# A change to a kernel

A Trainium2 kernel in Tile. Each change is traced through the code before it is run; then its result is given, and at the end why.

## The inputs

The reference program's inputs, by name, type and shape:

~~~text
x: float32 [1, 128, 512]
ctx_2048: float32 [1, 12544, 512]
L0_xattn_q_w: float32 [512, 512]
L0_xattn_q_b: float32 [512]
L0_xattn_k_w: float32 [512, 512]
L0_xattn_k_b: float32 [512]
L0_xattn_v_w: float32 [512, 512]
L0_xattn_v_b: float32 [512]
L0_xattn_k_img_w: float32 [512, 512]
L0_xattn_k_img_b: float32 [512]
L0_xattn_v_img_w: float32 [512, 512]
L0_xattn_v_img_b: float32 [512]
L0_xattn_o_w: float32 [512, 512]
L0_xattn_o_b: float32 [512]
L0_xattn_norm_q_w: float32 [512]
L0_xattn_norm_k_w: float32 [512]
L0_xattn_norm_k_img_w: float32 [512]
L0_attn_wq_codes: float32 [512, 2048]
L0_attn_wq_scales: float32 [16, 2048]
L0_attn_bq: float32 [2048]
L0_attn_wk_codes: float32 [512, 2048]
L0_attn_wk_scales: float32 [16, 2048]
L0_attn_bk: float32 [2048]
L0_attn_wv_codes: float32 [512, 2048]
L0_attn_wv_scales: float32 [16, 2048]
L0_attn_bv: float32 [2048]
L0_attn_wo_codes: float32 [2048, 512]
L0_attn_wo_scales: float32 [64, 512]
L0_attn_bo: float32 [512]
L0_ffn_gate_w: float32 [32, 512]
L0_ffn_gate_bias: float32 [32]
L0_ffn_w1: float32 [32, 512, 256]
L0_ffn_w2: float32 [32, 256, 512]
L0_ffn_w3: float32 [32, 512, 256]
L0_ffn_shared_gate: float32 [512, 512]
L0_ffn_shared_up: float32 [512, 512]
L0_ffn_shared_down: float32 [512, 512]
~~~

## The kernel

This version passes the check below. Parts that the changes do not touch are left out, as marked.

~~~python
import math
from contextlib import ExitStack
import concourse.bass as bass
import concourse.tile as tile
from concourse import mybir
from concourse._compat import with_exitstack
from concourse.masks import make_identity
FP = mybir.dt.float32
AF = mybir.ActivationFunctionType
ALU = mybir.AluOpType
AX = mybir.AxisListType
PSUM = bass.MemoryType.PSUM
P = 128
D = 512
NC = D // P
XH, XHD = 16, 32
IMG = 257
CHUNK = 512
# ... lines 19 to 21 left out
GH = 2
NG = SH // GH
GW = GH * SHD
# ... lines 25 to 30 left out
def general_block(ctx: ExitStack, tc: tile.TileContext, a: dict, out: bass.AP):
# ... lines 32 to 34 left out
    small = ctx.enter_context(tc.tile_pool(name="small", bufs=3))
    aw = ctx.enter_context(tc.tile_pool(name="aw", bufs=2))
    ps_a = ctx.enter_context(tc.tile_pool(name="ps_a", bufs=3, space=PSUM))
    ps_o = ctx.enter_context(tc.tile_pool(name="ps_o", bufs=1, space=PSUM))
    def bank(name, shape=(P, 512)):
        return ps_a.tile(list(shape), FP, tag="a", name=name)
# ... lines 41 to 48 left out
    def inv_sqrt(dst, src):
        m, n = src.shape
        nc.gpsimd.tensor_tensor(dst, src, neghalf[:m, :n], op=ALU.pow)
# ... lines 52 to 68 left out
        for nm in "qkv":
# ... lines 70 to 80 left out
    with ExitStack() as xs:
        ps_s = xs.enter_context(tc.tile_pool(name="ps_x", bufs=1, space=PSUM))
        wp = xs.enter_context(tc.tile_pool(name="xw", bufs=4))
        xc = xs.enter_context(tc.tile_pool(name="xc", bufs=1))
        rowp = xs.enter_context(tc.tile_pool(name="rowp", bufs=2))
        blk = xs.enter_context(tc.tile_pool(name="blk", bufs=2))
        krp = xs.enter_context(tc.tile_pool(name="krp", bufs=3))
        wide = xs.enter_context(tc.tile_pool(name="wide", bufs=3))
        vp_ = xs.enter_context(tc.tile_pool(name="vp_", bufs=5))
        spill = xs.enter_context(tc.tile_pool(name="spill", bufs=1, space=bass.MemoryType.DRAM))
        def load_w(nm):
            t = wp.tile([P, NC, D], FP, tag="w", name=f"w_{nm}")
            nc.sync.dma_start(out=t, in_=a[nm])
            return t
# ... lines 95 to 107 left out
        blocks, tiles = [], []
        m = -(-IMG // 3)
        blocks.append(("img", 0, IMG, [(o, min(m, IMG - o)) for o in range(0, IMG, m)]))
        for l0 in range(IMG, n_ctx, CHUNK):
            n = min(CHUNK, n_ctx - l0)
            blocks.append(("txt", l0, n, [(o, min(P, n - o)) for o in range(0, n, P)]))
        for b, (part, _, _, ts) in enumerate(blocks):
            for j, (o, m) in enumerate(ts):
                tiles.append((b, part, o, m))
        NB, NT = len(blocks), len(tiles)
        firsts = {"img": 0, "txt": len(blocks[0][3])}
        lasts = {"img": firsts["txt"] - 1, "txt": NT - 1}
        widest = {"img": blocks[0][3][0][1], "txt": P}
        tile0 = [0]
        for blk_ in blocks:
            tile0.append(tile0[-1] + len(blk_[3]))
        def row_groups(ts):
            got = []
# ... lines 126 to 131 left out
        ctx_sb, kraw, kdram = {}, {}, {}
        def load_ctx(b, again=""):
            _, l0, n, _ = blocks[b]
            t = blk.tile([P, NC, CHUNK], FP, tag="ctx", name=f"ctx{again}_{b}")
            nc.sync.dma_start(
                out=t[:, :, :n],
                in_=a["ctxT"][:, l0 : l0 + n].rearrange("(c p) l -> p c l", p=P),
            )
            ctx_sb[b] = t
        kw, vw, kb, vb = {}, {}, {}, {}
        qw = load_w("q_w")
# ... lines 143 to 163 left out
        nc.scalar.activation(qsq, q, AF.Square, accum_out=qss)
# ... lines 165 to 168 left out
        qn = xc.tile([P, D], FP, tag="qn", name="qn")
        nc.vector.scalar_tensor_tensor(qn, q, qr, nqw, ALU.mult, ALU.mult)
        qT = {}
        for part in ("img", "txt"):
# ... lines 173 to 179 left out
        sq = {}
        rinv = xc.tile([P, NT], FP, tag="rinv", name="rinv")
        def keys(b, o):
            part, _, n, _ = blocks[b]
            if o == 0:
                kraw[b] = krp.tile([P, NC, CHUNK], FP, tag="kraw", name=f"kraw_{b}")
                sq[b] = wide.tile([P, NC, CHUNK], FP, tag="wide", name=f"sq_{b}")
            kp = bank(f"kp_{b}_{o}")
            for c in range(NC):
                nc.tensor.matmul(
                    kp[:, :n],
                    lhsT=kw[part][:, c, o * P : (o + 1) * P],
                    rhs=ctx_sb[b][:, c, :n],
                    start=(c == 0),
                    stop=(c == NC - 1),
                )
            bias = kb[part][:, o : o + 1]
            nc.scalar.activation(kraw[b][:, o, :n], kp[:, :n], AF.Identity, bias=bias)
            nc.scalar.activation(sq[b][:, o, :n], kp[:, :n], AF.Square, bias=bias)
            if o == NC - 1:
                for w in (2, 1):
                    nc.gpsimd.tensor_tensor(
                        sq[b][:, :w, :n], sq[b][:, :w, :n], sq[b][:, w : 2 * w, :n], op=ALU.add
                    )
                kdram[b] = spill.tile([P, NC, n], FP, tag=f"kd_{b}", name=f"kd_{b}")
                nc.sync.dma_start(out=kdram[b], in_=kraw[b][:, :, :n])
        def key_norms(b):
            ts = blocks[b][3]
            sp = bank(f"ssq_{b}")
            for j, (o, m) in enumerate(ts):
                nc.tensor.matmul(
                    sp[:m, j : j + 1],
                    lhsT=sq[b][:, 0, o : o + m],
                    rhs=ones[:, 0:1],
                    start=True,
                    stop=True,
                )
            ms = small.tile([P, 4], FP, tag="ms", name=f"ms_{b}")
            for j0, j1, m in row_groups(ts):
                nc.vector.tensor_scalar(
                    ms[:m, j0:j1], sp[:m, j0:j1], 1.0 / D, 1e-6, ALU.mult, ALU.add
                )
                inv_sqrt(rinv[:m, tile0[b] + j0 : tile0[b] + j1], ms[:m, j0:j1])
        def scores(t, which):
            b, part, o, m = tiles[t]
            s = ps_s.tile([P, 4, CHUNK], FP, tag="s", name=f"s{which}_{t}")
            for g in range(NC):
                for i in range(4):
                    rows = slice(i * XHD, (i + 1) * XHD)
                    nc.tensor.matmul(
                        s[:m, i, g * P : (g + 1) * P],
                        lhsT=kraw[b][rows, g, o : o + m],
                        rhs=qT[part][rows, g, :],
                        start=True,
                        stop=True,
                    )
            return s
        mx, m_bc = {}, {}
        def largest(t):
            b, part, o, m = tiles[t]
            s = scores(t, "a")
            if t == firsts[part]:
                mx[part] = xc.tile([P, 4, CHUNK], FP, tag=f"mx_{part}", name=f"mx_{part}")
                nc.vector.tensor_scalar(mx[part][:m], s[:m], rinv[:m, t : t + 1], None, ALU.mult)
            else:
                nc.vector.scalar_tensor_tensor(
                    mx[part][:m], s[:m], rinv[:m, t : t + 1], mx[part][:m], ALU.mult, ALU.max
                )
        def query_max(part):
# ... lines 249 to 255 left out
            qm = small.tile([P, XH], FP, tag="qm", name=f"qm_{part}")
            nc.vector.tensor_reduce(qm, tp[:, :, :w], AX.X, ALU.max)
            dg = wide.tile([P, XH, P], FP, tag="wide", name=f"dg_{part}")
# ... lines 259 to 264 left out
            bp = ps_s.tile([P, 4, CHUNK], FP, tag="s", name=f"mb_{part}")
# ... lines 266 to 273 left out
            m_bc[part] = xc.tile([P, 4, CHUNK], FP, tag=f"mb_{part}", name=f"mb_{part}")
            nc.scalar.copy(m_bc[part], bp)
        vv = {}
        def values(t):
            b, part, o, m = tiles[t]
            vv[t] = vp_.tile([P, D], FP, tag="v", name=f"v_{t}")
            vp = bank(f"vp_{t}")
            for c in range(NC):
                nc.tensor.matmul(
                    vp[:m, :],
                    lhsT=ctx_sb[b][:, c, o : o + m],
                    rhs=vw[part][:, c, :],
                    start=(c == 0),
                    stop=(c == NC - 1),
                )
            nc.scalar.copy(vv[t][:m, :], vp[:m, :])
        LAG = 6
        slots = [(b, o) for b in range(NB) for o in range(NC)]
# ... lines 292 to 321 left out
        def load_keys(b):
            n = blocks[b][2]
            kraw[b] = krp.tile([P, NC, CHUNK], FP, tag="kraw", name=f"kback_{b}")
            nc.sync.dma_start(out=kraw[b][:, :, :n], in_=kdram[b])
        lsum, avp = {}, {}
        def weights(t):
            b, part, o, m = tiles[t]
            s = scores(t, "b")
            p = wide.tile([P, 4, CHUNK], FP, tag="wide", name=f"p_{t}")
            nc.vector.scalar_tensor_tensor(
                p[:m], s[:m], rinv[:m, t : t + 1], m_bc[part][:m], ALU.mult, ALU.subtract
            )
            nc.scalar.activation(p[:m], p[:m], AF.Exp)
            if t == firsts[part]:
                lsum[part] = xc.tile([P, 4, CHUNK], FP, tag=f"mx_{part}", name=f"l_{part}")
                nc.gpsimd.tensor_copy(lsum[part][:m], p[:m])
            else:
                nc.gpsimd.tensor_tensor(lsum[part][:m], lsum[part][:m], p[:m], op=ALU.add)
            return p
        def weigh(t, p):
            b, part, o, m = tiles[t]
            if t == firsts[part]:
                avp[part] = ps_o.tile([P, NC, P], FP, tag="o", name=f"av_{part}")
            for g in range(NC):
                for i in range(4):
                    hd = 4 * g + i
                    nc.tensor.matmul(
                        avp[part][i * XHD : (i + 1) * XHD, g, :],
                        lhsT=vv[t][:m, hd * XHD : (hd + 1) * XHD],
                        rhs=p[:m, i, g * P : (g + 1) * P],
                        start=(t == firsts[part] and g == 0),
                        stop=(t == lasts[part] and g == NC - 1),
                        skip_group_check=True,
                    )
        attT = {}
        def finish(part):
            w = widest[part]
            lp = bank(f"lsum_{part}")
# ... lines 360 to 382 left out
        ow = load_w("o_w")
# ... lines 384 to 404 left out
        nc.vector.tensor_tensor(att, attT["txt"], attT["img"], ALU.add)
# ... lines 406 to 410 left out
    ps_s = ctx.enter_context(tc.tile_pool(name="ps_s", bufs=2, space=PSUM))
# ... lines 412 to 442 left out
    for nm in ("shared_gate", "shared_up", "shared_down"):
# ... lines 444 to 455 left out
    def project(g):
        w = groups.pop(g)
        for nm in "qkv":
# ... lines 459 to 461 left out
        got = []
        for nm in "qk":
# ... lines 464 to 474 left out
            for k in range(GH):
                hd = g * GH + k
# ... lines 477 to 485 left out
        vp = bank(f"svp_{g}", (P, GW))
        for c in range(NC):
            nc.tensor.matmul(
                vp, lhsT=hT2[:, c, :], rhs=w["v"][0][:, c, :], start=(c == 0), stop=(c == NC - 1)
# ... lines 490 to 492 left out
        return (*got, v)
    def attend(g, qt, kt, v):
# ... lines 495 to 497 left out
        nm = small.tile([P, GH], FP, tag="snm", name=f"snm_{g}")
        nc.vector.tensor_reduce(nm, s, AX.X, ALU.max, negate=True)
        p = sa2.tile([P, GH, P], FP, tag="sp", name=f"sp_{g}")
        l = small.tile([P, GH], FP, tag="sl", name=f"sl_{g}")
        for k in range(GH):
            nc.scalar.activation(
                p[:, k, :], s[:, k, :], AF.Exp, bias=nm[:, k : k + 1], accum_out=l[:, k : k + 1]
            )
        rl = small.tile([P, GH], FP, tag="srl", name=f"srl_{g}")
        nc.vector.reciprocal(rl, l)
        tp = bank(f"spt_{g}", (P, GH, P))
# ... lines 509 to 511 left out
        nc.scalar.copy(pt, tp)
        o = bank(f"so_{g}", (P, GH, SHD))
# ... lines 514 to 518 left out
        for k in range(GH):
            hd = g * GH + k
            nc.vector.tensor_scalar(
                ao[:, :, hd * nb : (hd + 1) * nb, :].rearrange("s j b i -> s b j i"),
# ... lines 523 to 528 left out
    for g in range(NG):
        got = project(g)
# ... lines 531 to 540 left out
        if pending is not None:
            attend(*pending)
        pending = (g, *got)
# ... lines 544 to 561 left out
    before = sa.tile([P, E, E], FP, tag="before", name="before")
# ... lines 563 to 572 left out
    def top(t, n, k, name):
# ... lines 574 to 581 left out
        rank = small.tile([P, n], FP, tag=f"rank{n}", name=f"rank_{name}")
        nc.vector.tensor_reduce(rank, gt, AX.X, ALU.add)
        sel = small.tile([P, n], FP, tag=f"sel{n}", name=f"sel_{name}")
        nc.vector.tensor_scalar(sel, rank, float(k), None, ALU.is_lt)
        return sel
    lp = bank("gate_ps")
    for c in range(NC):
        nc.tensor.matmul(
            lp[:, :E], lhsT=hT3[:, c, :], rhs=gw[:, c, :], start=(c == 0), stop=(c == NC - 1)
        )
    prob = sa.tile([P, E], FP, tag="prob", name="prob")
    nc.scalar.activation(prob, lp[:, :E], AF.Sigmoid)
# ... lines 594 to 611 left out
    wsum = small.tile([P, 1], FP, tag="wsum", name="wsum")
    nc.vector.tensor_reduce(wsum, gate, AX.X, ALU.add)
    nc.vector.tensor_scalar(wsum, wsum, 1e-20, None, ALU.add)
    winv = small.tile([P, 1], FP, tag="winv", name="winv")
# ... lines 616 to 618 left out
    sp = ps_s.tile([P, 2, D], FP, tag="s", name="shared_ps")
    for k, nm in enumerate(("shared_gate", "shared_up")):
        for c in range(NC):
            nc.tensor.matmul(
                sp[:, k, :], lhsT=hT3[:, c, :], rhs=shared[nm][:, c, :], start=(c == 0), stop=(c == NC - 1)
            )
    ssig = sa.tile([P, D], FP, tag="ssig", name="ssig")
    nc.scalar.activation(ssig, sp[:, 0, :], AF.Sigmoid)
    nc.vector.tensor_tensor(ssig, ssig, sp[:, 0, :], ALU.mult)
    nc.vector.tensor_tensor(ssig, ssig, sp[:, 1, :], ALU.mult)
    sT = sa.tile([P, NC, P], FP, tag="sT", name="sT")
    def expert_up(e):
        w13, _ = experts[e]
# ... lines 632 to 642 left out
    def expert_down(e, hg):
        _, w2 = experts.pop(e)
        tp = bank(f"hgt_{e}", (P, 2, P))
# ... lines 646 to 648 left out
        nc.scalar.copy(ht, tp)
# ... lines 650 to 665 left out
    expert_down(*pending)
    res = sa.tile([P, D], FP, tag="res", name="res")
    nc.vector.tensor_tensor(res, acc, x2, ALU.add)
    nc.sync.dma_start(out=out, in_=res)
@with_exitstack
def fast_block(ctx: ExitStack, tc: tile.TileContext, a: dict, out: bass.AP, amiss: bass.AP):
    nc = tc.nc
# ... lines 673 to 679 stand in the diff
        return ps_a.tile(list(shape), FP, tag="a", name=name)
    x0 = const.tile([P, D], FP, tag="x0", name="x0")
    nc.sync.dma_start(out=x0, in_=a["x"])
    ident = const.tile([P, P], FP, tag="ident", name="ident")
    make_identity(nc, ident)
    ones = const.tile([P, P], FP, tag="ones", name="ones")
    nc.gpsimd.memset(ones, 1.0)
    neghalf = const.tile([P, 4], FP, tag="neghalf", name="neghalf")
    nc.gpsimd.memset(neghalf, -0.5)
    def inv_sqrt(dst, src):
        m, n = src.shape
        nc.gpsimd.tensor_tensor(dst, src, neghalf[:m, :n], op=ALU.pow)
    def layernorm(dst, src, name):
        st = small.tile([P, 6], FP, tag="ln_st", name=f"st_{name}")
        nc.vector.bn_stats(st, src)
        mv = small.tile([P, 2], FP, tag="ln_mv", name=f"mv_{name}")
        nc.vector.bn_aggr(mv, st)
        ve = small.tile([P, 1], FP, tag="ln_ve", name=f"ve_{name}")
        nc.vector.tensor_scalar(ve, mv[:, 1:2], 1e-5, None, ALU.add)
        rs = small.tile([P, 1], FP, tag="ln_rs", name=f"rs_{name}")
        inv_sqrt(rs, ve)
        return nc.vector.tensor_scalar(dst, src, mv[:, 0:1], rs, ALU.subtract, ALU.mult)
    def transpose4(dst, src, name):
        t = bank(f"tp_{name}", (P, NC, P))
        for c in range(NC):
            nc.tensor.transpose(t[:, c, :], src[:, c * P : (c + 1) * P], ident)
        nc.vector.tensor_copy(dst, t)
    def load_group(g):
        w = {}
        for nm in "qkv":
            t = aw.tile([P, 4, GW], FP, tag=f"w{nm}", name=f"w{nm}_{g}")
            nc.sync.dma_start(out=t, in_=a[f"w{nm}_codes"][g])
            s = aw.tile([P, GW], FP, tag=f"s{nm}", name=f"s{nm}_{g}")
# ... lines 713 to 715 left out
            )
            w[nm] = (t, s)
        return w
    groups = {}
    x1 = const.tile([P, D], FP, tag="x1", name="x1")
    x0ob = const.tile([P, D], FP, tag="x0ob", name="x0ob")
# ... lines 722 to 737 stand in the diff
            t = xc.tile([P, NC], FP, tag=f"col_{nm}", name=f"col_{nm}")
            src = a[nm]
            if len(src.shape) == 1:
                with nc.allow_non_contiguous_dma(reason="a column per chunk of 128 channels"):
                    nc.sync.dma_start(out=t, in_=src.rearrange("(c p) -> p c", p=P))
            else:
                nc.sync.dma_start(out=t, in_=src)
            return t
        blocks, tiles = [], []
        m = -(-IMG // 3)
        blocks.append(("img", 0, IMG, [(o, min(m, IMG - o)) for o in range(0, IMG, m)]))
        for l0 in range(IMG, n_ctx, CHUNK):
            n = min(CHUNK, n_ctx - l0)
            blocks.append(("txt", l0, n, [(o, min(P, n - o)) for o in range(0, n, P)]))
        for b, (part, _, _, ts) in enumerate(blocks):
            for o, m in ts:
                tiles.append((b, part, o, m))
        NB, NT = len(blocks), len(tiles)
        firsts = {"img": 0, "txt": len(blocks[0][3])}
        lasts = {"img": firsts["txt"] - 1, "txt": NT - 1}
        widest = {"img": blocks[0][3][0][1], "txt": P}
        tile0 = [0]
        for blk_ in blocks:
            tile0.append(tile0[-1] + len(blk_[3]))
        def row_groups(ts):
            got = []
            for j, (_, m) in enumerate(ts):
                if got and got[-1][2] == m:
                    got[-1][1] = j + 1
                else:
# ... lines 768 to 826 stand in the diff
                    lhsT=sq[b][:, 0, o : o + m],
                    rhs=ones[:, 0:1],
# ... lines 829 to 840 stand in the diff
            s = ps_s.tile([P, 4, CHUNK], FP, tag="s", name=f"s{which}_{t}")
            for g in range(NC):
                for i in range(4):
                    rows = slice(i * XHD, (i + 1) * XHD)
                    nc.tensor.matmul(
                        s[:m, i, g * P : (g + 1) * P],
                        lhsT=kraw[b][rows, g, o : o + m],
                        rhs=qT[part][rows, g, :],
                        start=True,
                        stop=True,
                    )
            return s
        mx, m_bc, qm = {}, {}, {}
        def largest(t, s):
# ... lines 855 to 861 stand in the diff
            else:
                nc.vector.scalar_tensor_tensor(
                    mx[part][:m], s[:m], rinv[:m, t : t + 1], mx[part][:m], ALU.mult, ALU.max
                )
        def query_max(part, name):
            w = widest[part]
            tp = ps_s.tile([P, XH, P], FP, tag="s", name=f"mt_{name}")
            flat = mx[part].rearrange("p i c -> p (i c)")
            for hd in range(XH):
                nc.tensor.transpose(
                    tp[:, hd, :w], flat[:w, hd * P : (hd + 1) * P], ident[:w, :w]
                )
# ... lines 874 to 882 stand in the diff
                bp = bank(f"mbp_{name}_{i}")
                nc.tensor.matmul(
                    bp,
                    lhsT=ones,
                    rhs=dg[:, 4 * i : 4 * i + 4, :].rearrange("p h q -> p (h q)"),
# ... lines 888 to 921 stand in the diff
            nc.scalar.activation(p[:m], p[:m], AF.Exp)
            return p, s
        def weigh(t, p, first, last):
            b, part, o, m = tiles[t]
            for g in range(NC):
                for i in range(4):
# ... lines 928 to 934 stand in the diff
                        skip_group_check=True,
                    )
        def add_up(lp, p, m, first, last):
            for i in range(4):
                nc.tensor.matmul(
                    lp[i * XHD : (i + 1) * XHD, :],
                    lhsT=ones[:m, :XHD],
                    rhs=p[:m, i, :],
                    start=first,
                    stop=last,
# ... lines 945 to 951 stand in the diff
        transpose4(hT, h, "hx")
        qp = bank("q_ps")
        for c in range(NC):
            nc.tensor.matmul(qp, lhsT=hT[:, c, :], rhs=qw[:, c, :], start=(c == 0), stop=(c == NC - 1))
        q = rowp.tile([P, D], FP, tag="h", name="q")
        nc.vector.tensor_tensor(q, qp, qb, ALU.add)
        qsq = rowp.tile([P, D], FP, tag="h", name="qsq")
        qss = small.tile([P, 1], FP, tag="qss", name="qss")
        nc.scalar.activation(qsq, q, AF.Square, accum_out=qss)
        qms = small.tile([P, 1], FP, tag="qms", name="qms")
# ... lines 962 to 970 stand in the diff
                qk, qn, 1.0 / math.sqrt(XHD), nk[part], ALU.mult, ALU.mult
# ... lines 972 to 1001 stand in the diff
        for t in range(tile0[1] + 1):
            nxt = weights(t) if t < tile0[1] else None
            if got is not None:
                k, m = t - 1, tiles[t - 1][3]
                if lp is None:
                    lp = bank("l_img")
# ... lines 1008 to 1013 stand in the diff
        nc.vector.tensor_tensor(
            att_img.rearrange("p g q -> p (g q)"),
            avp["img"].rearrange("p g q -> p (g q)"),
            rl,
            ALU.mult,
        )
        vbs = small.tile([P, NC], FP, tag="vbs", name="vbs")
        nc.gpsimd.tensor_tensor(vbs, vb["img"], vb["txt"], op=ALU.add)
# ... lines 1022 to 1035 stand in the diff
        UP_TO_DATE = (2, 6)
        lsum = xc.tile([P, 4, CHUNK], FP, tag="ls", name="ls")
        def into_sums(t, p, first):
            m = tiles[t][3]
            if first:
                nc.gpsimd.tensor_copy(lsum[:m], p[:m])
            else:
                nc.gpsimd.tensor_tensor(lsum[:m], lsum[:m], p[:m], op=ALU.add)
        def open_epoch(name):
            avp["txt"] = ps_o.tile([P, NC, P], FP, tag="o", name=f"av_{name}")
            if "av" in kept:
                nc.tensor.matmul(
                    avp["txt"].rearrange("p g q -> p (g q)"),
                    lhsT=ident,
                    rhs=kept["av"],
                    start=True,
                    stop=False,
                    skip_group_check=True,
                )
        def add_kept(lp):
            if "l" in kept:
                nc.tensor.matmul(
                    lp, lhsT=ident, rhs=kept["l"], start=True, stop=False, skip_group_check=True
# ... lines 1059 to 1083 stand in the diff
                pend = None
# ... lines 1085 to 1114 stand in the diff
                groups[1] = load_group(1)
        k, p = pend
        lpt = bank("lpt")
        first = add_kept(lpt)
        add_up(lpt, lsum, P, first, False)
        add_up(lpt, p, tiles[k][3], False, True)
        weigh(k, p, False, True)
        rl = rowp.tile([P, D], FP, tag="h", name="rl_txt")
        att = xc.tile([P, NC, P], FP, tag="hT", name="attT")
        op = bank("o_ps")
        for c in range(NC):
            cs = slice(c * P, (c + 1) * P)
            nc.vector.reciprocal(rl[:, cs], lpt[:, cs])
            nc.vector.tensor_tensor(att[:, c, :], avp["txt"][:, c, :], rl[:, cs], ALU.mult)
            nc.vector.tensor_tensor(att[:, c, :], att[:, c, :], att_img[:, c, :], ALU.add)
            nc.tensor.matmul(op, lhsT=att[:, c, :], rhs=ow[:, c, :], start=(c == 0), stop=(c == NC - 1))
        nc.vector.tensor_tensor(x1, op, x0ob, ALU.add)
        q_new = query_max("txt", "end")
        ex = small.tile([P, XH], FP, tag="ex", name="ex_end")
        nc.vector.tensor_tensor(ex, q_new, qm["txt"], ALU.subtract)
        nc.vector.tensor_tensor(over, over, ex, ALU.max)
    ps_s = ctx.enter_context(tc.tile_pool(name="ps_s", bufs=2, space=PSUM))
    sa = ctx.enter_context(tc.tile_pool(name="sa", bufs=1))
    sa2 = ctx.enter_context(tc.tile_pool(name="sa2", bufs=2))
    ew = ctx.enter_context(tc.tile_pool(name="ew", bufs=WBUFS))
    ffp = ctx.enter_context(tc.tile_pool(name="ffp", bufs=2))
# ... lines 1141 to 1167 left out
    for nm in ("shared_gate", "shared_up", "shared_down"):
# ... lines 1169 to 1180 left out
    def project(g):
        w = groups.pop(g)
        for nm in "qkv":
# ... lines 1184 to 1186 left out
        got = []
        for nm in "qk":
            pp = bank(f"{nm}p_{g}", (P, GH, P))
# ... lines 1190 to 1199 left out
            for k in range(GH):
                hd = g * GH + k
                if nm == "q":
                    nc.vector.tensor_scalar(
                        t[:, k, :], pp[:, k, :], bq[:, hd : hd + 1], qscale, ALU.add, ALU.mult
                    )
                else:
                    nc.scalar.activation(
                        t[:, k, :], pp[:, k, :], AF.Identity, bias=bk[:, hd : hd + 1]
                    )
            got.append(t)
        vp = bank(f"svp_{g}", (P, GW))
        for c in range(NC):
            nc.tensor.matmul(
                vp, lhsT=hT2[:, c, :], rhs=w["v"][0][:, c, :], start=(c == 0), stop=(c == NC - 1)
            )
        v = sa2.tile([P, GW], FP, tag="sv", name=f"sv_{g}")
        nc.vector.tensor_tensor(v, vp, bv[:, g * GW : (g + 1) * GW], ALU.add)
        return (*got, v)
    def attend(g, qt, kt, v):
# ... lines 1220 to 1222 left out
        nm = small.tile([P, GH], FP, tag="snm", name=f"snm_{g}")
        nc.vector.tensor_reduce(nm, s, AX.X, ALU.max, negate=True)
        p = sa2.tile([P, GH, P], FP, tag="sp", name=f"sp_{g}")
        l = small.tile([P, GH], FP, tag="sl", name=f"sl_{g}")
        for k in range(GH):
            nc.scalar.activation(
                p[:, k, :], s[:, k, :], AF.Exp, bias=nm[:, k : k + 1], accum_out=l[:, k : k + 1]
            )
        rl = small.tile([P, GH], FP, tag="srl", name=f"srl_{g}")
        nc.vector.reciprocal(rl, l)
        tp = bank(f"spt_{g}", (P, GH, P))
# ... lines 1234 to 1236 left out
        nc.scalar.copy(pt, tp)
        o = bank(f"so_{g}", (P, GH, SHD))
# ... lines 1239 to 1243 left out
        for k in range(GH):
            hd = g * GH + k
            nc.vector.tensor_scalar(
                ao[:, :, hd * nb : (hd + 1) * nb, :].rearrange("s j b i -> s b j i"),
# ... lines 1248 to 1253 left out
    for g in range(NG):
        got = project(g)
# ... lines 1256 to 1265 left out
        if pending is not None:
            attend(*pending)
        pending = (g, *got)
# ... lines 1269 to 1282 left out
    top_over = small.tile([P, 1], FP, tag="top_over", name="top_over")
    nc.vector.tensor_reduce(top_over, over, AX.X, ALU.max)
    far = small.tile([P, 1], FP, tag="far", name="far")
    nc.vector.tensor_scalar(far, top_over, FAR, None, ALU.is_gt)
    n_far = bank("n_far")
# ... lines 1288 to 1293 left out
    before = sa.tile([P, E, E], FP, tag="before", name="before")
# ... lines 1295 to 1318 left out
    lp = bank("gate_ps")
# ... lines 1320 to 1350 left out
    sp = ps_s.tile([P, 2, D], FP, tag="s", name="shared_ps")
    for k, nm in enumerate(("shared_gate", "shared_up")):
# ... lines 1353 to 1361 left out
    def expert_up(e):
        w13, _ = experts[e]
# ... lines 1364 to 1374 left out
    def expert_down(e, hg):
        _, w2 = experts.pop(e)
# ... lines 1377 to 1401 left out
def tile_block(tc: tile.TileContext, a: dict, out: bass.AP):
    nc = tc.nc
    with tc.tile_pool(name="guard", bufs=1) as gp:
# ... lines 1405 to 1421 left out
    for nm in ("q_w", "k_w", "v_w", "k_img_w", "v_img_w", "o_w"):
        a[nm] = _rows(i[x_ + nm].T)
    for nm in ("q_b", "v_b", "v_img_b", "o_b", "norm_q_w", "norm_k_w", "norm_k_img_w"):
        a[nm] = i[x_ + nm]
    for nm in ("k_b", "k_img_b"):
        a[nm] = i[x_ + nm].reshape(NC, P).T
    for nm in "qkv":
# ... lines 1429 to 1433 left out
    for nm in ("bq", "bk"):
        a[nm] = i[s_ + nm].reshape(SH, SHD).T
    for nm in ("bv", "bo"):
# ... lines 1437 to 1443 left out
    for nm in ("shared_gate", "shared_up", "shared_down"):
# ... lines 1445 to 1463 left out
~~~

## The check

Each version is built for the chip and then run in the instruction-level simulator with its race detector on. The run must end, and the outputs must be finite and agree with the reference within bounds. A version can fail by a data race, a semaphore race, a deadlock, NaN or inf, wrong values, a read of memory that it has not written, or a refusal by the build. The simulator fills memory that was never written with NaN and refuses most reads of bytes that still belong to an earlier tile. Tile gives a tile its slot at its first write; tiles of one tag take their slots in the order in which the code first writes them, while other ready work may be reordered; a deadlock over slots is found when the kernel is built.

## Change 1, to the kernel above

~~~diff
--- before.py
+++ after.py
@@ -673,7 +673,6 @@
     n_ctx = a["ctxT"].shape[1]
     const = ctx.enter_context(tc.tile_pool(name="const", bufs=1))
     small = ctx.enter_context(tc.tile_pool(name="small", bufs=3))
-    aw = ctx.enter_context(tc.tile_pool(name="aw", bufs=2))
     ps_a = ctx.enter_context(tc.tile_pool(name="ps_a", bufs=3, space=PSUM))
     ps_o = ctx.enter_context(tc.tile_pool(name="ps_o", bufs=1, space=PSUM))
     def bank(name, shape=(P, 512)):
@@ -722,16 +721,14 @@
     over = const.tile([P, XH], FP, tag="over", name="over")
     with ExitStack() as xs:
         ps_s = xs.enter_context(tc.tile_pool(name="ps_x", bufs=1, space=PSUM))
-        wp = xs.enter_context(tc.tile_pool(name="xw", bufs=4))
         xc = xs.enter_context(tc.tile_pool(name="xc", bufs=1))
         rowp = xs.enter_context(tc.tile_pool(name="rowp", bufs=2))
-        blk = xs.enter_context(tc.tile_pool(name="blk", bufs=3))
-        krp = xs.enter_context(tc.tile_pool(name="krp", bufs=2))
-        wide = xs.enter_context(tc.tile_pool(name="wide", bufs=4))
-        mbp = xs.enter_context(tc.tile_pool(name="mbp", bufs=2))
-        vp_ = xs.enter_context(tc.tile_pool(name="vp_", bufs=5))
-        def load_w(nm):
-            t = wp.tile([P, NC, D], FP, tag="w", name=f"w_{nm}")
+        two = xs.enter_context(tc.tile_pool(name="two", bufs=2))
+        early = ExitStack()
+        ep = early.enter_context(tc.tile_pool(name="early", bufs=3, side="right"))
+        def early_tile(name):
+            return ep.tile([P, NC, D], FP, tag="e", name=name)
+        def load_w(nm, t):
             nc.sync.dma_start(out=t, in_=a[nm])
             return t
         def load_cols(nm):
@@ -768,59 +765,64 @@
                     got.append([j, j + 1, m])
             return got
         ctx_sb, kraw = {}, {}
+        HALF = CHUNK // 2
         def load_ctx(b):
-            _, l0, n, _ = blocks[b]
-            t = blk.tile([P, NC, CHUNK], FP, tag="ctx", name=f"ctx_{b}")
+            part, l0, n, _ = blocks[b]
+            t = two.tile([P, NC, CHUNK], FP, tag="ctx", name=f"ctx_{b}")
+            if part == "txt" and n < CHUNK:
+                nc.vector.memset(t[:, :, n:], 0.0)
             nc.sync.dma_start(
                 out=t[:, :, :n],
                 in_=a["ctxT"][:, l0 : l0 + n].rearrange("(c p) l -> p c l", p=P),
             )
             ctx_sb[b] = t
         kw, vw, kb, vb = {}, {}, {}, {}
-        kw["img"] = load_w("k_img_w")
+        kw["img"] = load_w("k_img_w", early_tile("w_k_img_w"))
         load_ctx(0)
         kb["img"] = load_cols("k_img_b")
-        qw = load_w("q_w")
-        rows4 = wide.tile([P, 4, CHUNK], FP, tag="wide", name="rows4")
+        qw = load_w("q_w", early_tile("w_q_w"))
+        rows4 = xc.tile([P, 4, CHUNK], FP, tag="ls", name="rows4")
         for k, nm in enumerate(("q_b", "norm_q_w", "norm_k_img_w", "norm_k_w")):
             nc.sync.dma_start(out=rows4[:, k, :], in_=a[nm].partition_broadcast(P))
         qb, nqw = rows4[:, 0, :], rows4[:, 1, :]
         nk = {"img": rows4[:, 2, :], "txt": rows4[:, 3, :]}
-        kw["txt"] = load_w("k_w")
+        vw["img"] = load_w("v_img_w", early_tile("w_v_img_w"))
+        kw["txt"] = load_w("k_w", xc.tile([P, NC, D], FP, tag="kw", name="w_k_w"))
         kb["txt"] = load_cols("k_b")
         load_ctx(1)
-        vw["txt"] = load_w("v_w")
+        vw["txt"] = load_w("v_w", xc.tile([P, NC, D], FP, tag="vw", name="w_v_w"))
         vb["img"] = load_cols("v_img_b")
         vb["txt"] = load_cols("v_b")
         nc.sync.dma_start(out=x0ob, in_=a["o_b"].partition_broadcast(P))
         nc.gpsimd.tensor_tensor(x0ob, x0ob, x0, op=ALU.add)
+        ow = load_w("o_w", xc.tile([P, NC, D], FP, tag="ow", name="w_o_w"))
         sq = {}
         rinv = xc.tile([P, NT], FP, tag="rinv", name="rinv")
-        def keys(b, o):
-            part, _, n, _ = blocks[b]
+        def img_keys(o):
+            n = blocks[0][2]
             if o == 0:
-                kraw[b] = krp.tile([P, NC, CHUNK], FP, tag="kraw", name=f"kraw_{b}")
-                sq[b] = wide.tile([P, NC, CHUNK], FP, tag="wide", name=f"sq_{b}")
-            kp = bank(f"kp_{b}_{o}")
+                kraw[0] = two.tile([P, NC, CHUNK], FP, tag="kraw", name="kraw_0")
+                sq[0] = xc.tile([P, NC, CHUNK], FP, tag="sq", name="sq_0")
+            kp = bank(f"kp_{o}")
             for c in range(NC):
                 nc.tensor.matmul(
                     kp[:, :n],
-                    lhsT=kw[part][:, c, o * P : (o + 1) * P],
-                    rhs=ctx_sb[b][:, c, :n],
+                    lhsT=kw["img"][:, c, o * P : (o + 1) * P],
+                    rhs=ctx_sb[0][:, c, :n],
                     start=(c == 0),
                     stop=(c == NC - 1),
                 )
-            bias = kb[part][:, o : o + 1]
-            nc.scalar.activation(kraw[b][:, o, :n], kp[:, :n], AF.Identity, bias=bias)
-            nc.scalar.activation(sq[b][:, o, :n], kp[:, :n], AF.Square, bias=bias)
+            bias = kb["img"][:, o : o + 1]
+            nc.scalar.activation(kraw[0][:, o, :n], kp[:, :n], AF.Identity, bias=bias)
+            nc.scalar.activation(sq[0][:, o, :n], kp[:, :n], AF.Square, bias=bias)
             if o == NC - 1:
                 for w in (2, 1):
                     nc.gpsimd.tensor_tensor(
-                        sq[b][:, :w, :n], sq[b][:, :w, :n], sq[b][:, w : 2 * w, :n], op=ALU.add
+                        sq[0][:, :w, :n], sq[0][:, :w, :n], sq[0][:, w : 2 * w, :n], op=ALU.add
                     )
-        def key_norms(b):
-            ts = blocks[b][3]
-            sp = bank(f"ssq_{b}")
+        def key_norms(b, js):
+            ts = [blocks[b][3][j] for j in js]
+            sp = bank(f"ssq_{b}_{js[0]}")
             for j, (o, m) in enumerate(ts):
                 nc.tensor.matmul(
                     sp[:m, j : j + 1],
@@ -829,12 +831,116 @@
                     start=True,
                     stop=True,
                 )
-            ms = small.tile([P, 4], FP, tag="ms", name=f"ms_{b}")
+            ms = small.tile([P, 4], FP, tag="ms", name=f"ms_{b}_{js[0]}")
+            t0 = tile0[b] + js[0]
             for j0, j1, m in row_groups(ts):
                 nc.vector.tensor_scalar(
                     ms[:m, j0:j1], sp[:m, j0:j1], 1.0 / D, 1e-6, ALU.mult, ALU.add
                 )
-                inv_sqrt(rinv[:m, tile0[b] + j0 : tile0[b] + j1], ms[:m, j0:j1])
+                inv_sqrt(rinv[:m, t0 + j0 : t0 + j1], ms[:m, j0:j1])
+        def quarters(w):
+            return {
+                (0, 0): w[:, 0:2, :HALF],
+                (0, 1): w[:, 0:2, HALF:],
+                (1, 0): w[:, 2:4, :HALF],
+                (1, 1): w[:, 2:4, HALF:],
+            }
+        right = {}
+        def weight_sums(kind, w):
+            q = quarters(w)
+            t = xc.tile([P, 3, 2, HALF], FP, tag=f"{kind}t", name=f"{kind}t")
+            t2, t3, t4 = (t[:, k, :, :] for k in range(3))
+            nc.vector.tensor_tensor(t3, q[1, 1], q[0, 1], ALU.subtract)
+            nc.vector.tensor_tensor(q[0, 1], q[0, 1], q[0, 0], ALU.subtract)
+            nc.vector.tensor_tensor(t2, q[1, 1], q[0, 1], ALU.subtract)
+            nc.vector.tensor_tensor(t4, q[1, 0], t2, ALU.subtract)
+            right[kind] = {1: q[0, 0], 2: q[1, 0], 3: q[1, 1], 4: t4, 5: q[0, 1], 6: t2, 7: t3}
+        left = {}
+        def ctx_sums(b):
+            q = quarters(ctx_sb[b])
+            t = xc.tile([P, 4, 2, HALF], FP, tag="xsum", name=f"xs_{b}")
+            s1, s2, s3, s4 = (t[:, k, :, :] for k in range(4))
+            sub = ALU.subtract
+            nc.gpsimd.tensor_tensor(s1, q[0, 1], q[1, 1], op=ALU.add)
+            nc.gpsimd.tensor_tensor(s2, s1, q[0, 0], op=sub)
+            nc.gpsimd.tensor_tensor(s4, q[1, 0], s2, op=sub)
+            nc.gpsimd.tensor_tensor(s3, q[0, 0], q[0, 1], op=sub)
+            left[b] = {1: q[0, 0], 2: q[1, 0], 3: s4, 4: q[1, 1], 5: s1, 6: s2, 7: s3}
+        vv, part_of, banks = {}, {}, {}
+        def product(kind, b, k, first):
+            x, w = left[b][k], right[kind][k]
+            if first:
+                banks[kind] = bank(f"{kind}p{k}_{b}", (P, 2, HALF))
+            t = banks[kind]
+            for h in range(2):
+                hs = slice(h * P, (h + 1) * P)
+                for c in range(2):
+                    lhs, rhs = (w[:, c, hs], x[:, c, :]) if kind == "k" else (x[:, c, hs], w[:, c, :])
+                    nc.tensor.matmul(
+                        t[:, h, :],
+                        lhsT=lhs,
+                        rhs=rhs,
+                        start=(first and h == 0 and c == 0),
+                        stop=(h == 1 and c == 1),
+                        skip_group_check=True,
+                    )
+            return t
+        def piece(kind, nm):
+            t = part_of[kind, nm] = xc.tile([P, 2, HALF], FP, tag=f"{kind}{nm}", name=f"{kind}{nm}")
+            return t
+        def finish_quarter(kind, b, i, j, t, more):
+            if kind == "v":
+                dst = vv[b][:, 2 * i : 2 * i + 2, j * HALF : (j + 1) * HALF]
+                if more is None:
+                    nc.scalar.copy(dst, t)
+                else:
+                    nc.vector.tensor_tensor(dst, t, more, ALU.add)
+                return
+            for h in range(2):
+                o = 2 * j + h
+                dst = kraw[b][:, o, i * HALF : (i + 1) * HALF]
+                bias = kb["txt"][:, o : o + 1]
+                if more is None:
+                    nc.scalar.activation(dst, t[:, h, :], AF.Identity, bias=bias)
+                else:
+                    nc.vector.scalar_tensor_tensor(
+                        dst, t[:, h, :], bias, more[:, h, :], ALU.add, ALU.add
+                    )
+        def squares(b, i):
+            ks = slice(i * HALF, (i + 1) * HALF)
+            if i == 0:
+                sq[b] = xc.tile([P, NC, CHUNK], FP, tag="sq", name=f"sq_{b}")
+            nc.scalar.activation(sq[b][:, :, ks], kraw[b][:, :, ks], AF.Square)
+            for w in (2, 1):
+                nc.gpsimd.tensor_tensor(
+                    sq[b][:, :w, ks], sq[b][:, :w, ks], sq[b][:, w : 2 * w, ks], op=ALU.add
+                )
+        def step(b, k):
+            for kind in "kv":
+                if k == 1:
+                    if kind == "k":
+                        kraw[b] = two.tile([P, NC, CHUNK], FP, tag="kraw", name=f"kraw_{b}")
+                    else:
+                        vv[b] = two.tile([P, NC, D], FP, tag="v", name=f"v_{b}")
+                    nc.scalar.copy(piece(kind, "p1"), product(kind, b, 1, True))
+                elif k == 2:
+                    finish_quarter(kind, b, 0, 0, product(kind, b, 2, False), None)
+                elif k == 6:
+                    t = product(kind, b, 6, True)
+                    nc.vector.tensor_tensor(piece(kind, "z"), t, part_of[kind, "p1"], ALU.add)
+                elif k == 5:
+                    t = product(kind, b, 5, True)
+                    nc.vector.tensor_tensor(piece(kind, "w"), t, part_of[kind, "z"], ALU.add)
+                elif k == 3:
+                    finish_quarter(kind, b, 0, 1, product(kind, b, 3, False), part_of[kind, "z"])
+                elif k == 7:
+                    finish_quarter(kind, b, 1, 1, product(kind, b, 7, True), part_of[kind, "w"])
+                elif k == 4:
+                    finish_quarter(kind, b, 1, 0, product(kind, b, 4, False), part_of[kind, "z"])
+            if k == 3:
+                squares(b, 0)
+            if k == 4:
+                squares(b, 1)
         qT = {}
         def scores(t, which):
             b, part, o, m = tiles[t]
@@ -855,7 +961,7 @@
             b, part, o, m = tiles[t]
             if t == firsts[part]:
                 if part == "img":
-                    mx[part] = wide.tile([P, 4, CHUNK], FP, tag="wide", name="mx_img")
+                    mx[part] = early_tile("mx_img")
                 else:
                     mx[part] = xc.tile([P, 4, CHUNK], FP, tag="mx", name="mx_txt")
                 nc.vector.tensor_scalar(mx[part][:m], s[:m], rinv[:m, t : t + 1], None, ALU.mult)
@@ -874,9 +980,8 @@
             q_m = xc.tile([P, XH], FP, tag=f"qm_{name}", name=f"qm_{name}")
             nc.vector.tensor_reduce(q_m, tp[:, :, :w], AX.X, ALU.max)
             return q_m
-        def on_all(q_m, name):
-            dg = wide.tile([P, XH, P], FP, tag="wide", name=f"dg_{name}")
-            t = mbp.tile([P, 4, CHUNK], FP, tag="mb", name=f"mb_{name}")
+        def on_all(q_m, dst, name, d=None):
+            dg = two.tile([P, XH, P], FP, tag="p", name=f"dg_{name}")
             for i in range(4):
                 for hd in range(4 * i, 4 * i + 4):
                     nc.vector.tensor_scalar(dg[:, hd, :], ident, q_m[:, hd : hd + 1], None, ALU.mult)
@@ -888,34 +993,34 @@
                     start=True,
                     stop=True,
                 )
-                nc.scalar.copy(t[:, i, :], bp)
-            return t
-        vv = {}
-        def values(t):
-            b, part, o, m = tiles[t]
-            if part == "txt":
-                vv[t] = vp_.tile([P, D], FP, tag="v", name=f"v_{t}")
-            elif t == firsts[part]:
-                vimg = wide.tile([P, 4, CHUNK], FP, tag="wide", name="v_img")
-                for k in range(len(blocks[b][3])):
-                    vv[t + k] = vimg[:, k, :]
+                if d is not None:
+                    r = slice(i * XHD, (i + 1) * XHD)
+                    nc.vector.scalar_tensor_tensor(
+                        d[r, :], bp[r, :], -1.0, dst[r, i, :], ALU.mult, ALU.add
+                    )
+                nc.scalar.copy(dst[:, i, :], bp)
+            if d is not None:
+                nc.scalar.activation(d, d, AF.Exp)
+        def img_values(t):
+            _, _, o, m = tiles[t]
+            if t == 0:
+                vv[0] = early_tile("v_img")
             vp = bank(f"vp_{t}")
             for c in range(NC):
                 nc.tensor.matmul(
                     vp[:m, :],
-                    lhsT=ctx_sb[b][:, c, o : o + m],
-                    rhs=vw[part][:, c, :],
+                    lhsT=ctx_sb[0][:, c, o : o + m],
+                    rhs=vw["img"][:, c, :],
                     start=(c == 0),
                     stop=(c == NC - 1),
                 )
-            nc.scalar.copy(vv[t][:m, :], vp[:m, :])
+            nc.scalar.copy(vv[0][:m, t, :], vp[:m, :])
         lsum, avp = {}, {}
-        fresh = {"l": True, "av": True}
         kept = {}
         def weights(t):
             b, part, o, m = tiles[t]
             s = scores(t, "b")
-            p = wide.tile([P, 4, CHUNK], FP, tag="wide", name=f"p_{t}")
+            p = two.tile([P, 4, CHUNK], FP, tag="p", name=f"p_{t}")
             nc.vector.scalar_tensor_tensor(
                 p[:m], s[:m], rinv[:m, t : t + 1], m_bc[part][:m], ALU.mult, ALU.subtract
             )
@@ -928,7 +1033,7 @@
                     hd = 4 * g + i
                     nc.tensor.matmul(
                         avp[part][i * XHD : (i + 1) * XHD, g, :],
-                        lhsT=vv[t][:m, hd * XHD : (hd + 1) * XHD],
+                        lhsT=vv[b][:m, t - tile0[b], hd * XHD : (hd + 1) * XHD],
                         rhs=p[:m, i, g * P : (g + 1) * P],
                         start=(first and g == 0),
                         stop=(last and g == NC - 1),
@@ -945,7 +1050,7 @@
                     skip_group_check=True,
                 )
         for o in range(NC):
-            keys(0, o)
+            img_keys(o)
         h = rowp.tile([P, D], FP, tag="h", name="h_x")
         layernorm(h, x0, "x")
         hT = xc.tile([P, NC, P], FP, tag="hT", name="hT_x")
@@ -962,9 +1067,10 @@
         nc.vector.tensor_scalar(qms, qss, 1.0 / D, 1e-6, ALU.mult, ALU.add)
         qr = small.tile([P, 1], FP, tag="qr", name="qr")
         inv_sqrt(qr, qms)
-        qn = xc.tile([P, D], FP, tag="qn", name="qn")
+        qn = xc.tile([P, D], FP, tag="kept_l", name="qn")
         nc.vector.scalar_tensor_tensor(qn, q, qr, nqw, ALU.mult, ALU.mult)
-        keys(1, 0)
+        for t in range(tile0[1]):
+            img_values(t)
         for part in ("img", "txt"):
             qk = rowp.tile([P, D], FP, tag="h", name=f"qk_{part}")
             nc.vector.scalar_tensor_tensor(
@@ -972,30 +1078,38 @@
             )
             qT[part] = xc.tile([P, NC, P], FP, tag=f"qT_{part}", name=f"qT_{part}")
             transpose4(qT[part], qk, f"q_{part}")
-        vw["img"] = load_w("v_img_w")
+        key_norms(0, [0, 1, 2])
         load_ctx(2)
-        key_norms(0)
-        keys(1, 1)
+        ctx_sums(1)
+        weight_sums("k", kw["txt"])
+        weight_sums("v", vw["txt"])
+        step(1, 1)
         largest(0, scores(0, "a"))
-        keys(1, 2)
+        step(1, 2)
+        step(1, 6)
         largest(1, scores(1, "a"))
-        keys(1, 3)
+        step(1, 5)
         largest(2, scores(2, "a"))
+        step(1, 3)
+        step(1, 7)
+        qm["img"] = query_max("img", "img")
+        key_norms(1, [0, 1])
+        step(1, 4)
+        m_bc["img"] = early_tile("mb_img")
+        m_bc["txt"] = xc.tile([P, 4, CHUNK], FP, tag="mb", name="mb_txt")
+        on_all(qm["img"], m_bc["img"], "img")
+        ctx_sums(2)
         t1 = tile0[1]
         n1 = len(blocks[1][3])
-        values(t1)
-        qm["img"] = query_max("img", "img")
-        key_norms(1)
-        m_bc["img"] = on_all(qm["img"], "img")
-        for k in range(n1):
-            largest(t1 + k, scores(t1 + k, "a"))
-            if k + 1 < n1:
-                values(t1 + k + 1)
+        largest(t1, scores(t1, "a"))
+        step(2, 1)
+        key_norms(1, [2, 3])
+        largest(t1 + 1, scores(t1 + 1, "a"))
+        step(2, 2)
+        largest(t1 + 2, scores(t1 + 2, "a"))
+        step(2, 6)
+        largest(t1 + 3, scores(t1 + 3, "a"))
         qm["txt"] = query_max("txt", "t0")
-        for t in range(tile0[1]):
-            values(t)
-        m_bc["txt"] = on_all(qm["txt"], "t0")
-        ow = load_w("o_w")
         avp["img"] = ps_o.tile([P, NC, P], FP, tag="o", name="av_img")
         lp = None
         got = None
@@ -1008,6 +1122,8 @@
                 add_up(lp, got[0], m, k == 0, k == lasts["img"])
                 weigh(k, got[0], k == 0, k == lasts["img"])
             got = nxt
+            if t == 0:
+                on_all(qm["txt"], m_bc["txt"], "t0")
         rl = rowp.tile([P, D], FP, tag="h", name="rl_img")
         nc.vector.reciprocal(rl, lp)
         att_img = xc.tile([P, NC, P], FP, tag="att_img", name="att_img")
@@ -1022,14 +1138,7 @@
         nc.gpsimd.tensor_tensor(
             att_img, att_img, vbs.unsqueeze(2).to_broadcast([P, NC, P]), op=ALU.add
         )
-        def close_epoch(name):
-            d = rowp.tile([P, D], FP, tag="h", name=f"dm_{name}")
-            for i in range(4):
-                r = slice(i * XHD, (i + 1) * XHD)
-                nc.vector.tensor_tensor(
-                    d[r, :], m_bc["txt"][r, i, :], m_new[r, i, :], ALU.subtract
-                )
-            nc.scalar.activation(d, d, AF.Exp)
+        def close_epoch(name, d):
             for nm, src in (("l", lpt), ("av", avp["txt"].rearrange("p g q -> p (g q)"))):
                 kept[nm] = xc.tile([P, D], FP, tag=f"kept_{nm}", name=f"kept_{nm}_{name}")
                 nc.vector.tensor_tensor(kept[nm], src, d, ALU.mult)
@@ -1059,25 +1168,22 @@
                 )
             return "l" not in kept
         open_epoch("t0")
+        early.close()
+        aw = ctx.enter_context(tc.tile_pool(name="aw", bufs=2, side="right"))
         epoch_first = t1
         pend = None
-        switch = {}
-        for blk_i, e in enumerate(UP_TO_DATE):
-            switch[tile0[e + 1] - 1] = blk_i
         due = None
+        SLOTS = (((1,), (2,)), ((6,), ()), ((5,), (3,)), ((7,), (4,)))
         for t in range(t1, NT):
             b, part, o, m = tiles[t]
             j = t - tile0[b]
-            if b + 1 < NB:
-                keys(b + 1, j)
-            if t >= t1 + n1:
-                values(t)
-            if j == 0 and b > 1:
-                key_norms(b)
-            if j == 0 and b + 2 < NB and b > 1:
-                load_ctx(b + 2)
-            if j == 0 and b == 1:
-                load_ctx(3)
+            front, back = SLOTS[j] if b + 1 < NB else ((), ())
+            if b == 1:
+                front, back = ((), (5,), (), (7,))[j], ((), (3,), (), (4,))[j]
+            for k in front:
+                step(b + 1, k)
+            if b > 1 and j == 1:
+                key_norms(b, [2, 3])
             if due == t:
                 k, p = pend
                 weigh(k, p, False, True)
@@ -1085,30 +1191,42 @@
                 lpt = bank(f"lpt_{t}")
                 first = add_kept(lpt)
                 add_up(lpt, lsum, P, first, True)
-                close_epoch(f"{t}")
-                m_bc["txt"] = m_new
+                close_epoch(f"{t}", d)
                 open_epoch(f"{t}")
                 epoch_first = t
                 due = None
             p, s = weights(t)
             if t >= t1 + n1:
                 largest(t, s)
-            if t != NT - 1:
-                into_sums(t, p, t == epoch_first)
             if pend is not None:
                 k, pk = pend
                 weigh(k, pk, "av" not in kept and k == epoch_first, False)
             pend = (t, p)
-            if t in switch:
+            for k in back:
+                step(b + 1, k)
+            if due == t + 1:
+                d = rowp.tile([P, D], FP, tag="h", name=f"dm_{t}")
+                on_all(q_new, m_bc["txt"], f"t{t}", d)
+            if j == 3:
+                if b + 1 < NB:
+                    key_norms(b + 1, [0, 1])
+                if b + 2 < NB:
+                    ctx_sums(b + 2)
+                if b + 3 < NB:
+                    load_ctx(b + 3)
+            if j == 0 and b == 1:
+                load_ctx(3)
+            if t != NT - 1:
+                into_sums(t, p, t == epoch_first)
+            if j == len(blocks[b][3]) - 1 and b in UP_TO_DATE:
                 q_new = query_max("txt", f"t{t}")
-                if switch[t] == 0:
+                if b == UP_TO_DATE[0]:
                     nc.vector.tensor_tensor(over, q_new, qm["txt"], ALU.subtract)
                 else:
                     ex = small.tile([P, XH], FP, tag="ex", name=f"ex_{t}")
                     nc.vector.tensor_tensor(ex, q_new, qm["txt"], ALU.subtract)
                     nc.vector.tensor_tensor(over, over, ex, ALU.max)
                 qm["txt"] = q_new
-                m_new = on_all(q_new, f"t{t}")
                 due = t + 2
             if b == NB - 4 and j == 0:
                 groups[0] = load_group(0)
~~~

### Trace

1. The diff in order.
- The `aw` pool moves to after `early.close()`, on the right side.
- `xw`, `blk`, `krp`, `wide`, `mbp` and `vp_` give way to `two` (bufs=2; tags ctx, kraw, v, p), more tags in `xc` (bufs=1), and `early` (bufs=3, tag e).
- `load_w` now takes a tile. `load_ctx` zeroes the tail of a short text block.
- `img_keys` handles image keys. `key_norms` takes a tile list.
- `weight_sums`, `ctx_sums`, `product`, `piece`, `finish_quarter`, `squares` and `step` form text keys and values from seven half-size products.
- `on_all` writes a given destination and optionally `d`. `img_values` and `weigh` use `vv[b]` by tile index.
- The prelude and main loop are reordered. `close_epoch` receives `d`.

2. Is the seven-product algebra right? In the context, `q[a, b]` has contraction half a and token half b, so A21 is `q[0, 1]` and A12 is `q[1, 0]`. The code gives s1 = A21+A22, s2 = s1-A11, s4 = A12-s2 and s3 = A11-A21. Weights give t3 = B22-B12, T1 = B12-B11 in place of `q[0, 1]`, t2 = B22-T1 and t4 = B21-t2. Then:
- k=1,2 give P1+P2 = C11.
- k=6 gives z = P1+P6.
- k=5 gives w = z+P5, and k=3 gives P5+P3+z = C12.
- k=7 gives P7+w = C22, and k=4 gives P7+P4+z = C21, with t4's sign already reversed.

All four quarters land at the indices that `finish_quarter` names. The values are right on paper.

3. Does accumulation survive in the bank? `product` sets `start=(first and h == 0 and c == 0)`. The one starting matmul clears the whole bank over all four quadrants. The h=1 columns then find clear bits and overwrite, and c=1 adds. The Trainium skill's PSUM page states this behaviour. The second product (k=2, 3 or 4) has no start and adds to set bits. The scalar or vector read between the two products leaves those bits alone. This closes.

4. Are three "a" banks enough? Step 1 leaves a key bank and a value bank open until step 2. In the prelude `key_norms(1, [2, 3])` falls between `step(2, 1)` and `step(2, 2)` and takes the third bank. `key_norms(1, [0, 1])` between steps 7 and 4 does likewise. In the main loop `lpt` comes at j=1 of the block after an update, when steps 1, 2 and 6 have run, and these leave nothing open. Of its own banks the image loop holds `l_img` alone, and `on_all` runs at t=0 before it opens. Pool ps_a has 3 banks, ps_o 1 and ps_x 4, so 8 in all.

5. Do the "e" tiles rotate? First writes are w_k_img_w, w_q_w, w_v_img_w, v_img, mx_img, mb_img. v_img needs an old slot: w_k_img_w ended with `img_keys(3)`. mx_img follows q's matmuls. mb_img comes after `img_values(2)` has ended w_v_img_w. None waits on its own later work.

6. Tags in `two`: ctx_2 replaces ctx_0 after `img_values`; ctx_3 replaces ctx_1 after `step(1, 4)`. In the image loop p_0 stays live while dg_t0 takes the other slot, and p_1 takes that slot after dg_t0's matmuls. At an update, dg takes p_{t-1}'s slot after its `weigh`. These close.

7. The single-slot tags of `xc` need each name expanded. Fixed ones include:
`vw["txt"] = load_w("v_w", xc.tile([P, NC, D], FP, tag="vw", name="w_v_w"))`
`kw["txt"] = load_w("k_w", xc.tile([P, NC, D], FP, tag="kw", name="w_k_w"))`
The generated ones include `tag=f"{kind}t"`, giving kt and vt, and in `piece`, `tag=f"{kind}{nm}"`. Calls pass nm = "p1", "z" and "w" with kind "k" or "v". They give kp1, kz, **kw**, vp1, vz and **vw**. So `piece("k", "w")` asks for tag "kw" in the pool that holds w_k_w, with bufs=1. `piece("v", "w")` does the same with w_v_w.

8. Is w_k_w dead when the piece is first written? `right["k"]` keeps `1: q[0, 0]`, `2: q[1, 0]`, `3: q[1, 1]` and `5: q[0, 1]`, all slices of w_k_w. In the prelude:
- `step(1, 1)`, `step(1, 2)` and `step(1, 6)` run: kp1 and kz have their own slots.
- `step(1, 5)` runs `product("k", 1, 5, True)`, then `tensor_tensor(piece("k", "w"), t, part_of["k", "z"], ALU.add)`, the first write of tag kw's second tile.
- `step(1, 3)` afterwards reads `right["k"][3]`, which is w_k_w. Steps 1, 2, 3 and 5 of block 2 and every later text block read it too.

The slot is freed only when all those reads are done.

9. Can those reads go ahead without the write? `step(1, 7)` consumes `part_of["k", "w"]` to finish C22 of block 1, and kraw_1 then feeds `squares`, `key_norms` and `scores`. Key product 5's bank cannot be released until the blocked add reads it. Product 7's key bank cannot be released until its `finish_quarter` has read the missing piece. With three banks, and with `two` holding only two kraw tiles, products of later blocks cannot all pass. Kraw_3 would need kraw_1's slot, whose score readers wait on that piece. So the last read of w_k_w waits, through kraw and banks, for the piece, while the piece waits for that last read. No reordering of ready work breaks the ring. The larger tile size does not help: sharing a tag means sharing the one slot.

10. Could the build refuse for space first? Per partition, `xc` has eight 8 KiB tags (ls, kw, vw, ow, sq, xsum, mx, mb), 12 KiB of kt and vt, and about 20 KiB of smaller ones, near 96 KiB. `two` is 64 KiB, `early` 24 KiB and `rowp` 4 KiB. With about 7 KiB in printed `const` tiles this is about 195 KiB, plus small tiles, against about 208 KiB. The sum does not point to a refusal, although a few lines are left out.

11. Is the in-place m_bc update safe? `on_all` computes `d` = old - new from `dst[r, i, :]` before `nc.scalar.copy(dst[:, i, :], bp)`. It runs after `weights(t)` of the old epoch, and `close_epoch` then uses `d`. Operands are one PSUM and one SBUF tensor, at matching partitions. Other shared tags are in sequence: rows4 with lsum on "ls", and qn with kept_l. Each earlier tile is finished first.

12. The algebra, bank count and the "e", ctx and p rotations hold. The fault that remains is the tag collision on "kw" (and again on "vw"): a second tile wants the sole slot of a weight tile whose remaining reads depend on that second tile. It is certain on every schedule and is met while slots are assigned, before any value is computed. The forecast is a deadlock over slots, found at build.

Verdict before the run: it deadlocks (chance of passing: 3 in 100).

### Result

The version deadlocked.

~~~text
DeadlockException: Deadlock detected!
Tile ctx_3_796 (needed by I-797, InstDMACopy from kernel.py::774) is waiting for a slot of tag 'ctx' of pool 'two' (bufs=2); all of that tag's slots are held by ctx_1_119, ctx_2_243.
Tile xs_2_468 (needed by I-469, InstTensorTensor from kernel.py::864) is waiting for a slot of tag 'xsum' of pool 'xc' (bufs=1); all of that tag's slots are held by xs_1_245.
Tile kw_343 (needed by I-344, InstTensorTensor from kernel.py::933) is waiting for a slot of tag 'kw' (without tag= or offset=, a tile's tag is its name) of pool 'xc' (bufs=1); all of that tag's slots are held by w_k_w_115.
Tile vw_350 (needed by I-351, InstTensorTensor from kernel.py::933) is waiting for a slot of tag 'vw' (without tag= or offset=, a tile's tag is its name) of pool 'xc' (bufs=1); all of that tag's slots are held by w_v_w_121.
Tile vp7_1_392 (needed by I-393, InstMatmult from kernel.py::879) is waiting for a slot of tag 'a' of pool 'ps_a' (bufs=3); all of that tag's slots are held by kp5_1_338, kp7_1_385, vp5_1_345.
Tile sa_4_514 (needed by I-515, InstMatmult from kernel.py::951) is waiting for a slot of tag 's' of pool 'ps_x' (bufs=1); all of that tag's slots are held by sa_3_473.
If the tiles on a line above must be live at the same time, raise bufs= for their tag or give some of them another tag.
  line 1578, in kernel: with tile.TileContext(nc) as tc:
~~~

## Trying a fix

Steps 7 and 8 found it: `piece` forms tags kw and vw, so kw_343 and vw_350 wait for w_k_w_115 and w_v_w_121 in `xc` (bufs=1). The vp7_1, xs_2, ctx_3 and sa_4 lines follow from that. The pieces need tags of their own.

~~~diff
--- before.py
+++ after.py
@@ -887,5 +887,5 @@
             return t
         def piece(kind, nm):
-            t = part_of[kind, nm] = xc.tile([P, 2, HALF], FP, tag=f"{kind}{nm}", name=f"{kind}{nm}")
+            t = part_of[kind, nm] = xc.tile([P, 2, HALF], FP, tag=f"part_{kind}{nm}", name=f"part_{kind}{nm}")
             return t
         def finish_quarter(kind, b, i, j, t, more):
~~~

With their own tags the pieces no longer wait for the weights. Two more tags cost 4 KiB per partition, about 200 KiB in all against 208. A second fault could show at kraw_2: its write in `step(2, 2)` waits for the image scores on kraw_0, which come later in the code. They do not need kraw_2, and the two banks left can rotate meanwhile, so this should close. Values under the race detector remain untested. Chance of passing: 77 in 100.

The patched version was refused by the build.

~~~text
ValueError: Not enough space for pool "aw" with 30 kb per partition, max_allocated=0 in MemoryType.SB. There was 27.25 kb per partition left
  Pool allocated at kernel.py:1172
  line 1579, in kernel: tile_block(tc, aps, out)
  line 1522, in tile_block: with tc.tile_pool(name="guard", bufs=1) as gp:
~~~

### A second try, on top of the first

The deadlock is no longer reported, so the first cause stands, but its patch fell short on space. The new message concerns `aw`, opened after `early.close()`: it needs 30 KiB per partition and finds 27.25. The first forecast compared a total holding the 24 KiB of `early` with 208; `aw` asks for 6 KiB more than `early` gave back. The two tags added for the w pieces take 2 KiB each, 4 KiB in all; the shortage is 2.75. A repair has to give these 4 KiB back without using the weights' slots. The p1 piece is last read by step 6's add, before step 5 first writes w; w is last read in step 7, before the next block's step 1 writes p1. So w can share p1's slot, while z, read until step 4, keeps its own.

~~~diff
--- before.py
+++ after.py
@@ -887,5 +887,5 @@
             return t
         def piece(kind, nm):
-            t = part_of[kind, nm] = xc.tile([P, 2, HALF], FP, tag=f"part_{kind}{nm}", name=f"part_{kind}{nm}")
+            t = part_of[kind, nm] = xc.tile([P, 2, HALF], FP, tag=f"part_{kind}{'z' if nm == 'z' else 'p1'}", name=f"part_{kind}{nm}")
             return t
         def finish_quarter(kind, b, i, j, t, more):
~~~

Four piece tags remain instead of six, so 27.25 + 4 = 31.25 KiB should be left for the 30 that `aw` needs. In the shared slot the order is p1, w, p1, w; each tile's last read comes before the next one's first write, and none feeds back. The risk left is what the refusal hid: kraw_2 waiting for the image scores on kraw_0, which do not need it, and values or races not yet run. Chance of passing: 80 in 100.

The patched version passed the check.

The pass confirms that separate tags and the shared p1/w slot remove the ring and leave room for `aw`; the version was not run on a chip. The patch cures the fault and keeps the change. It gives up one overlap: the next block's p1 copy waits for step 7's read of w. "so the first cause stands" came too early: a refusal for space does not show the deadlock gone; the pass does. Nor did a repair have to give back all 4 KiB, as the second try says: the missing 2.75 KiB would have been enough for `aw`.

## Why change 1 failed

Tiles of one tag in one pool share that tag's bufs slots, as the message states it, whether the tag is a literal or built from arguments. Before the change the weights lay in `xw` under tag "w" with four slots, and no piece existed. The ring is shorter than step 9 has it: `product("k", 1, 3, False)` reads the weight and adds into product 5's bank, which the blocked add must read first.

The refusal gives a second rule: a pool opened after another is closed has to fit in what that one gave back plus what was left.

The trace in hindsight. The forecast was right and reached the real cause in steps 7 and 8. Step 10 counted `early` at 24 KiB but not `aw`, which takes its place with 30. The failing version would have had 31.25 KiB for it, by the second try's sum, so no refusal followed there; the first try's two extra tags used up that margin. The deadlock tested no values. The patched version keeps the product code and passes, which bears out steps 2 and 3.

To carry over. When a helper builds pool tags from its arguments, expand the string for every call and compare it with every other tag of that pool, fixed or built. Where more tiles share a tag than it has bufs, check that the last use of the tile whose slot is taken does not depend on the later tile's first write. Before adding a tag as the cure, add up the space again at each point where a pool opens.
